# A change to a kernel

A Trainium2 kernel in raw Bass. Each change is traced through the code before it is run; then its result is given, and at the end why.

## The inputs

From the reference program:

~~~python
kernel_name = 'mk_xattn_seq_d2_seqx_r4_0f86f0'
~~~

The reference program's inputs, by name, type and shape:

~~~text
x: float32 [4, 512, 512]
ctx_2048: float32 [4, 64, 512]
mask_BxS2_bf1: bool [4, 64]
mask_BxS2_ik0: int32 [4, 64]
L0_xattn_ln1_w: float32 [512]
L0_xattn_ln1_b: float32 [512]
L0_xattn_q_w: float32 [512, 512]
L0_xattn_q_b: float32 [512]
L0_xattn_k_w: float32 [512, 512]
L0_xattn_k_b: float32 [512]
L0_xattn_v_w: float32 [512, 512]
L0_xattn_v_b: float32 [512]
L0_xattn_cproj_w: float32 [512, 512]
L0_xattn_cproj_b: float32 [512]
L0_xattn_ln2_w: float32 [512]
L0_xattn_ln2_b: float32 [512]
L0_xattn_fc_w: float32 [512, 2048]
L0_xattn_fc_b: float32 [2048]
L0_xattn_proj_w: float32 [2048, 512]
L0_xattn_proj_b: float32 [512]
L1_xattn_q_w: float32 [512, 512]
L1_xattn_q_b: float32 [512]
L1_xattn_kv_w: float32 [512, 1024]
L1_xattn_kv_b: float32 [1024]
L1_xattn_out_w: float32 [512, 512]
L1_xattn_out_b: float32 [512]
L1_xattn_postnorm_w: float32 [512]
L1_xattn_mlp_w1: float32 [512, 2048]
L1_xattn_mlp_b1: float32 [2048]
L1_xattn_mlp_w2: float32 [2048, 512]
L1_xattn_mlp_b2: float32 [512]
~~~

## The kernel

This version passes the check below. Parts that the changes do not touch are left out, as marked.

~~~python
from contextlib import ExitStack
import concourse.bass as bass
from concourse import mybir
F32 = mybir.dt.float32
F32R = mybir.dt.float32r
U8 = mybir.dt.uint8
I32 = mybir.dt.int32
ACT = mybir.ActivationFunctionType
ALU = mybir.AluOpType
AX_X = mybir.AxisListType.X
ds = bass.ds
P = 128
B, S, D = 4, 512, 512
C = 64
H, HD = 16, 32
INNER = 4 * D
KT = D // P
TT = S // P
HG = P // HD
G = H // HG
# ... lines 21 to 30 left out
ONE = 1
# ... lines 32 to 35 left out
        self.before = mlp_units
# ... lines 37 to 45 left out
EARLY = H - HG
# ... lines 47 to 81 left out
FIRST = ([f"nT{k}" for k in range(KT)] + ["nC", "nQ0", "nK0", "nKC0", "nQ1", "nK1", "nKC1"]
         + [f"nV{t}" for t in range(TT - 1)] + ["nR00"] + [f"nV{t}" for t in range(TT - 1, TT + 1)])
def first_max(t, part):
    at = 2 * t + part
    if t == TT - 1:
# ... lines 87 to 93 stand in the diff
    out = ["Q2"] + p(0) + ["Q3"] + n("T0") + p(1) + n("T1")
    out += n("T2") + p(2) + n("T3") + p(3) + n("Q0", "Q1")
    return out + ([f"O{t}" for t in range(TT)] if last else [])
FRONT, BODY, REAR = "front", "body", "rear"
UNITS0 = {FRONT: results0(True, False), BODY: results0(False, False), REAR: results0(False, True)}
USES0 = len(UNITS0[BODY])
BEGIN0 = {FRONT: len(FIRST0), BODY: len(FIRST0) + len(UNITS0[FRONT]) - USES0}
BEGIN0[REAR] = BEGIN0[BODY]
def use0(u, kind=None):
    return FIRST0.index(u) if kind is None else BEGIN0[kind] + UNITS0[kind].index(u)
def since(b, per, n):
    return b * per + ((max(n, 0) if isinstance(b, int) and b == 0 else n) + ONE)
# ... lines 106 to 108 left out
def use1(u, last=False, first=False):
    return FIRST.index(u) if first else len(FIRST) + BODIES1[last].index(u)
def split1(u, last=False, first=False):
# ... lines 112 to 127 left out
def at(base, b, per, n):
    return b * per + (base + max(n, 0) + ONE)
def program(nc, x, ctx, mask_bool, mask_int, w, x1, xm, x2, q_parts, k_parts, out):
    es = ExitStack()
    with es:
        def sb(name, shape, dt):
            return es.enter_context(nc.sbuf_tensor(name, shape, dt))
        started = []
        def sem(name):
            started.append(es.enter_context(nc.semaphore(name)))
            return started[-1]
        bank = [es.enter_context(nc.psum_tensor(f"bank{i}", [P, 512], F32)) for i in range(8)]
        W = sb("W", [P, 4, 2, KT, D], F32R)
        raw = sb("raw", [P, 2, D], F32)
        ident = sb("ident", [P, P], F32)
        cols = sb("cols", [P, 80], F32)
# ... lines 144 to 156 left out
        FA = sb("FA", [P, max(NF_ATT, NF_MLP)], F32)
# ... lines 158 to 164 left out
        nT = rows_[0:H // 2, :].rearrange("p (s a n) -> p s a n", s=2, a=2)
        zeros = rows_[H:H + 1, :].bitcast(F32)
        ones = rows_[33:34, :].bitcast(F32)
        pick = rows_[C:C + EARLY, :].bitcast(F32)
        pick_last = rows_[3 * HD:3 * HD + HG * TT, :].bitcast(F32)
# ... lines 170 to 175 left out
        VP = VP_.rearrange("p (t h n) -> p t h n", t=5, h=H)
# ... lines 177 to 194 left out
        xT0 = xT0_.rearrange("p (h k n) -> p h k n", h=2, k=KT)
# ... lines 196 to 202 left out
        hm_, mx_, sm_, rc_, tok0_, res0_, ex_, pn_, ct0_, wk_ = cut(FA, [
# ... lines 204 to 206 left out
        tok0 = tok0_.rearrange("p (t n) -> p t n", t=TT)
# ... lines 208 to 213 left out
        first_w = [t.rearrange("p (k n) -> p k n", k=KT) for t in (wk_, pn_, res0_, wk_)]
# ... lines 215 to 225 left out
        ident_ready = sem("ident_ready")
        par_loaded = sem("par_loaded")
        par_turned = sem("par_turned")
        consts = sem("consts")
# ... lines 230 to 264 left out
        raw_loaded = [es.enter_context(nc.semaphore(f"raw_loaded{i}")) for i in range(2)]
        w0_loaded = [sem(f"w0_loaded{i}") for i in range(4)]
        mask_loaded = sem("mask_loaded")
        zeroed = sem("zeroed")
        w0_hi = sem("w0_hi")
        w0_kv = sem("w0_kv")
        w0_qo = sem("w0_qo")
# ... lines 272 to 281 left out
        g_hi = sem("g_hi")
        g_lo = sem("g_lo")
# ... lines 284 to 299 stand in the diff
        mask2f = ex_[0:1, 576:576 + B * C]
        def tokens(t):
            return t.rearrange("b (t p) d -> p b t d", p=P)
        tok_loaded = sem("tok_loaded")
# ... lines 304 to 309 left out
        pb0_full = sem("pb0_full")
        pb0_free = sem("pb0_free")
# ... lines 312 to 317 stand in the diff
        q_hi_ready = sem("q_hi_ready")
        kh_ready = sem("kh_ready")
        kl_ready = sem("kl_ready")
        k_spread = sem("k_spread")
# ... lines 322 to 327 left out
        prob_ready = sem("prob_ready")
# ... lines 329 to 340 left out
        passed = sem("passed")
        def wait_apart(eng, *waits):
# ... lines 343 to 348 stand in the diff
            def inputs0(nb):
                sp.dma_start(tok0, tokens(x)[:, ds(nb, 1), :, :]).then_inc(tok_loaded, 16)
            def weights0(i):
# ... lines 352 to 375 stand in the diff
            def tokens_ahead(L, q):
                sp.dma_start(raws[L.index][q], tokens((x1, x2)[L.index])[:, q // 2, (q % 2) * HALF:(q % 2 + 1) * HALF, :])\
                    .then_inc(nt_loaded[q % 4], 16)
            def attention0():
                src, dst = tokens(x), tokens(x1)
                def residual(b, t):
                    sp.dma_start(res0[:, t:t + 1, :], src[:, ds(b, 1), t:t + 1, :]).then_inc(res_loaded, 16)
                def store(b, t):
# ... lines 384 to 390 stand in the diff
                            sp.wait_ge(pb0_free, since(b, USES0, use0(f"pO{t}", kind) + 1))
# ... lines 392 to 394 left out
                        if kind == REAR and t == 0:
                            wait_apart(sp, (w0_qo, 2 * KT + ONE))
                            for q in range(4):
                                tokens_ahead(LAYERS[0], q)
                    if kind == REAR:
                        for t in range(TT):
                            sp.wait_ge(pb0_free, since(b, USES0, use0(f"O{t}", kind) + 1))
                            store(b, t)
                sp.dma_start(brow[:, :], w["cproj_b"].partition_broadcast(P)).then_inc(brow_loaded, 16)
                sp.wait_ge(w0_qo, KT + ONE)
# ... lines 405 to 408 left out
            def inputs1(nb):
                sp.dma_start(tok, tokens(xm)[:, ds(nb, 1), :, :]).then_inc(x_loaded, 16)
                sp.dma_start(ctok, ctx[ds(nb, 1), :, :].rearrange("o c d -> (o c) d")).then_inc(c_loaded, 16)
            def attention1():
                src, dst = tokens(xm), tokens(x2)
# ... lines 414 to 437 left out
                def batch(b, last):
# ... lines 439 to 451 left out
                    for c in range(G):
# ... lines 453 to 459 left out
                        turned = max_turns(c, last)
# ... lines 461 to 536 left out
            def mlp(L):
# ... lines 538 to 544 left out
                dst = tokens((xm, out)[L.index])
# ... lines 546 to 583 left out
                sp.wait_ge(layer_stored[b], 32 + ONE)
        @block.gpsimd
# ... lines 586 to 597 stand in the diff
            pool.memset(VB_[:, :].bitcast(F32), 0.0).then_inc(zeroed, 1)
            pool.wait_ge(zeroed, 4 + ONE)
            for j in range(HG):
                pool.memset(HM[j * HD:(j + 1) * HD, j:j + 1], 1.0).then_inc(zeroed, 1)
            pool.wait_ge(zeroed, 4 + HG + ONE)
# ... lines 603 to 612 left out
            def load(srcs, u, before):
                if u == 0:
                    pool.wait_ge(w_lo, before + ONE)
                    pool.dma_start(raw[:, 0, :], srcs[0]).then_inc(raw_loaded[0], 16)
                if u + 1 < len(srcs):
                    if before + u:
                        pool.wait_ge(w_lo, before + u + ONE)
                    pool.dma_start(raw[:, (u + 1) % 2, :], srcs[u + 1]).then_inc(raw_loaded[(u + 1) % 2], 16)
# ... lines 621 to 624 left out
            def rows(m, k, c0=0):
# ... lines 626 to 647 left out
            def mlp_group_weights(L, g):
# ... lines 649 to 652 left out
                if g == 0 and L.index == 0:
                    pool.wait_ge(pb0_full, since(B - 1, USES0, use0("Q3", REAR) + 1))
                elif g == 0:
                    pool.wait_ge(pb_full, at(0, B - 1, USES, use1("KC3", True) + 1))
                elif g == 1 and L.index == 0:
                    pool.wait_ge(pb0_full, since(B - 1, USES0, use0("O3", REAR) + 1))
# ... lines 659 to 663 left out
                for u in range(2 * KT):
                    load(srcs, u, before)
                    s, k = slot + u // KT, u % KT
                    split([(W[:, s, 0, k, :], W[:, s, 1, k, :])], [raw[:, u % 2, :]], u, before)
                    yield
            def mlp_weights(L, start):
                for g in range(start, NGRP):
                    for _ in mlp_group_weights(L, g):
# ... lines 672 to 682 stand in the diff
                                HM.unsqueeze(2).to_broadcast([P, HG, C]), ALU.mult)
                        last.then_inc(k_spread, 1)
                def probs(b, c):
                    for u in (2 * c, 2 * c + 1):
                        pool.wait_ge(s0_inv, since(b, 2 * G, u + 1))
                        wait_apart(pool, (pt_full, since(b, 2 * G, 2 * c - 2)))
                        pool.tensor_tensor(pn[:, u % 4, :].rearrange("p (m n) -> p m n", m=8),
                                           ex[:, u % 2, :].rearrange("p (m n) -> p m n", m=8),
                                           rc[:, u % 2, :].unsqueeze(2).to_broadcast([P, 8, C]),
                                           ALU.mult).then_inc(prob_ready, 1)
                def residual(b, ago):
                    pool.wait_ge(res_loaded, since(b, 16 * TT, 16 * TT * (1 - ago)))
                    for t in range(TT):
                        pool.tensor_tensor(res0[:, t, :], res0[:, t, :], brow[:, :], ALU.add).then_inc(res_biased, 1)
# ... lines 697 to 722 left out
            def attention1():
                def batch(b, last):
                    more = mlp_group_weights(LAYERS[1], 0) if last else None
                    for n in range(BSTEP):
                        m, r = C if STEPS[n % NSTEP][1] == TT else P, n % PRING
                        if lo_by_pool(n):
                            wait_apart(pool, (p_exp, at(0, b, BSTEP, n + 1)))
                            pool.tensor_tensor(pl[0:m, r, :], pf[0:m, r, :], ph[0:m, r, :].bitcast(F32),
                                               ALU.subtract).then_inc(p_lo_pool, 1)
                        elif not hi_by_act(n):
                            wait_apart(pool, (p_exp, at(0, b, BSTEP, n + 1)), (pv_step, at(0, b, BSTEP, n - PRING + 1)))
                            pool.tensor_scalar(ph[0:m, r, :], pf[0:m, r, :], 1.0, 0.0,
                                               ALU.mult, ALU.add).then_inc(p_hi, 1)
# ... lines 736 to 738 left out
                        if t >= 0 and at_t == 2:
                            wait_apart(pool, (xres_loaded, at(0, b, 16, 16)))
                            pool.tensor_tensor(tok[:, t, :], tok[:, t, :], brow[:, :], ALU.add).then_inc(xres_biased, 1)
                    if last:
                        for _ in more:
                            pass
                pool.wait_ge(brow_loaded, 16 * 3 + ONE)
# ... lines 746 to 757 stand in the diff
            attention1()
            mlp_weights(LAYERS[1], 1)
        @block.scalar
        def _(act):
            def sqrt_mlp(L, nb):
                wait_apart(act, (var_ready, at(base(L, 1), nb, 1, 1)))
                act.activation(sdev[:, :], mv[:, :, 1], ACT.Sqrt,
                               bias=cols[:, NPAR + L.index:NPAR + L.index + 1]).then_inc(sd_ready, 1)
# ... lines 766 to 779 left out
            def attention0():
                def sqrt(nb):
                    act.wait_ge(var0_ready, at(0, nb, 1, 1))
                    act.activation(sdev[:, :], mv[:, :, 1], ACT.Sqrt, bias=cols[:, NPAR:NPAR + 1])\
                        .then_inc(sd0_ready, 1)
                def full(b, u, kind=None):
                    n = use0(u, kind)
# ... lines 787 to 793 stand in the diff
                    act.activation(xT0[:, 0, k, :], src[:, :], ACT.Copy).then_inc(in_hi, 1)
                def context(i):
                    src = full(0, f"C{i}")
# ... lines 797 to 803 stand in the diff
                def values(b, kind):
                    act.wait_ge(v_full, b + 1 + ONE)
                    if kind != FRONT:
                        act.wait_ge(o0_full, since(b, G, 0))
                    for i in range(2):
                        for a in range(PAIRS):
                            rows, o = slice(i * C, (i + 1) * C), (2 * a + i) * HD
# ... lines 811 to 814 left out
                def q_hi(b, u, kind, of):
                    c = int(u[-1])
                    src = full(b, u, kind)
                    act.wait_ge(s0_full, since(of, 2 * G, 2 * c - 2))
                    act.activation(qg[:, c % 2, 0, :], src[:, :], ACT.Identity, bias=par("q_b", c))\
                        .then_inc(q_hi_ready, 1)
# ... lines 821 to 834 left out
                def batch(b, kind):
# ... lines 836 to 859 left out
                    if kind != FRONT:
                        act.wait_ge(pb0_full, since(b, USES0, use0("pO3", kind) + 1))
# ... lines 862 to 871 left out
                    if ahead:
                        q_hi(b, "nQ1", kind, b + 1)
                    else:
                        o_hi_(b, 3)
                        turned_mlp(LAYERS[0], 0, 2, 2)
                        turned_mlp(LAYERS[0], 0, 3, 3)
                def weights_hi(i):
# ... lines 879 to 901 stand in the diff
                    batch(b, BODY)
                batch(B - 1, REAR)
            def attention1():
                def full(b, u, last, first):
                    n = use1(u, last, first)
                    act.wait_ge(pb_full, at(0, b, USES, n + 1))
                    return bank[n % 2]
                def hi(b, u, last=False, first=False):
# ... lines 910 to 917 left out
                    if kind[0] == "T":
                        dst, src = xT[:, 0, int(kind[1:]), :], src[:, :]
                    elif kind == "C":
                        dst, src = cT[:, 0, :, :], src[:, 0:KT * C].rearrange("p (k n) -> p k n", k=KT)
                    elif kind[0] == "V":
# ... lines 923 to 926 left out
                        dst, src = VP[0:m, t, :, 0:HD], src[0:m, :].rearrange("p (h d) -> p h d", h=H)
# ... lines 928 to 1043 left out
            act.wait_ge(consts, 2 + ONE)
# ... lines 1045 to 1049 left out
        def _(dve):
            own = [0]
            def link(ins):
                own[0] += 1
                ins.then_inc(dve_own, 1)
                dve.wait_ge(dve_own, own[0] + ONE)
            def norm0(nb):
# ... lines 1057 to 1064 stand in the diff
                for t in range(TT):
                    last = dve.bn_aggr(mv[:, t, :], stats[:, t, :])
# ... lines 1067 to 1075 left out
            def norm_stats(L, nb):
# ... lines 1077 to 1088 left out
                else:
                    op.then_inc(normed, 1)
                    dve.wait_ge(normed, before + 2 + ONE)
                    dve.tensor_tensor(sdev[:, :], mv[:, :, 0], mv[:, :, 0], ALU.mult).then_inc(normed, 1)
                    dve.wait_ge(normed, before + 3 + ONE)
                    dve.tensor_tensor(mv[:, :, 1], mv[:, :, 1], sdev[:, :], ALU.add).then_inc(var_ready, 1)
# ... lines 1095 to 1097 left out
            def norm_apply(L, q):
# ... lines 1099 to 1101 left out
                for t in range(HALF):
                    i = HALF * (q % 2) + t
                    dst, src = halves[q][:, t, :], raws[L.index][q][:, t, :]
                    if L.index == 0:
                        op = dve.tensor_scalar(dst, src, mv[:, i, 0:1], rstd[:, i:i + 1], ALU.subtract, ALU.mult)
                    else:
                        op = dve.tensor_scalar(dst, src, rstd[:, i:i + 1], None, ALU.mult)
                op.then_inc(normed, 1)
            def turned_mlp(L, nb, u, b3=3):
                k, where = 2 * (u % 2), slice((u // 2) * HALF * P, (u // 2 + 1) * HALF * P)
                wait_apart(dve, (y_hi, at(base(L, 4), nb, 4, u + 1)))
                split_lo(yT[:, nb, 1, k:k + 2, where], bank[b3][:, :].rearrange("p (k n) -> p k n", k=2),
# ... lines 1114 to 1119 stand in the diff
            dve.memset(cols[:, NPAR + 1:NPAR + 2], 1e-6).then_inc(consts, 1)
            dve.wait_ge(mask_loaded, 32 + ONE)
            link(dve.tensor_copy(maskf, maskr))
            link(dve.tensor_reduce(anyk[:, :], maskf.rearrange("p (b c) -> p b c", b=B), AX_X, ALU.max))
            link(dve.tensor_scalar(maskf[0:1, :], maskf[0:1, :], 1.0, BIG, ALU.subtract, ALU.mult))
            dve.tensor_copy(mask2f, mask2)
            link(dve.tensor_tensor(kbias[0:1, 0, :].rearrange("p (b c) -> p b c", b=B),
                                   maskf[0:1, :].rearrange("p (b c) -> p b c", b=B),
                                   anyk[0:1, :].unsqueeze(2).to_broadcast([1, B, C]), ALU.mult))
            link(dve.tensor_scalar(kbias[0:1, 1, :], mask2f, 0.0, -BIG, ALU.is_equal, ALU.mult))
            dve.tensor_scalar(anyk[:, :], anyk[:, :], float(SCALE0), None, ALU.mult)
# ... lines 1131 to 1147 stand in the diff
                    dve.wait_ge(c_hi, i + 1 + ONE)
# ... lines 1149 to 1164 stand in the diff
                        for a in range(PAIRS):
                            rows, o = slice(i * C, (i + 1) * C), (2 * a + i) * HD
                            last = dve.tensor_tensor(
                                VB[rows, 1, :, a, o:o + HD],
                                bank[6][0:C, :].rearrange("p (c n) -> p c n", c=G)[:, :, o:o + HD],
                                VB[rows, 0, :, a, o:o + HD].bitcast(F32), ALU.subtract)
                    last.then_inc(v_free, 1)
                def q_lo(of, u, kind=None):
                    c = int(u[-1])
                    dve.wait_ge(q_hi_ready, at(0, of, G, c + 1))
                    dve.scalar_tensor_tensor(out=qg[:, c % 2, 1, :], in0=bank[use0(u, kind) % 2][:, :],
                                             scalar=par("q_b", c), in1=qg[:, c % 2, 0, :].bitcast(F32),
                                             op0=ALU.add, op1=ALU.subtract).then_inc(pb0_free, 1)
                def less_max(b, c):
                    for u in (2 * c, 2 * c + 1):
                        s_ = bank[2 + u % 2][:, :].rearrange("p (m n) -> p m n", m=8)
                        dve.wait_ge(s0_full, since(b, 2 * G, u + 1))
                        dve.tensor_reduce(mx[:, u % 2, :], s_, AX_X, ALU.max).then_inc(s0_max, 1)
                        dve.wait_ge(s0_max, since(b, 2 * G, u + 1))
                        dve.wait_ge(prob_ready, since(b, 2 * G, u - 1))
                        dve.tensor_tensor(ex[:, u % 2, :].rearrange("p (m n) -> p m n", m=8), s_,
                                          mx[:, u % 2, :].unsqueeze(2).to_broadcast([P, 8, C]),
                                          ALU.subtract).then_inc(s0_less, 1)
                def inv_sum(b, c):
                    for u in (2 * c, 2 * c + 1):
                        dve.wait_ge(s0_exp, since(b, 2 * G, u + 1))
                        dve.tensor_reduce(sm[:, u % 2, :], ex[:, u % 2, :].rearrange("p (m n) -> p m n", m=8),
                                          AX_X, ALU.add).then_inc(s0_sum, 1)
                        dve.wait_ge(s0_sum, since(b, 2 * G, u + 1))
                        dve.reciprocal(rc[:, u % 2, :], sm[:, u % 2, :]).then_inc(s0_inv, 1)
# ... lines 1195 to 1209 left out
                def batch(b, kind):
# ... lines 1211 to 1264 left out
                    else:
                        o_lo_(b, 3)
                        turned_mlp(LAYERS[0], 0, 2, 2)
                        turned_mlp(LAYERS[0], 0, 3, 3)
                        for t in range(TT):
                            projected(b, t, f"O{t}", kind, 0)
                def weights_lo(i):
                    for k in range(KT):
                        dve.wait_ge(w0_hi, KT * (0, 2)[i] + k + 1 + ONE)
# ... lines 1274 to 1295 stand in the diff
                batch(B - 1, REAR)
            def attention1():
                def lo(b, u, last=False, first=False):
# ... lines 1299 to 1312 left out
                    elif kind[0] == "Q":
                        dve.scalar_tensor_tensor(out=qt[:, 1, :], in0=src[:, :], scalar=par("q_b1", int(kind[1:])),
                                                 in1=qt[:, 0, :].bitcast(F32), op0=ALU.add,
                                                 op1=ALU.subtract).then_inc(pb_free, 1)
                    else:
                        o, n = (S, C) if kind[1] == "C" else (0, S)
                        dve.scalar_tensor_tensor(out=kt[:, 1, o:o + n], in0=src[:, 0:n], scalar=par("k_b1", int(kind[-1])),
                                                 in1=kt[:, 0, o:o + n].bitcast(F32), op0=ALU.add,
                                                 op1=ALU.subtract).then_inc(pb_free, 1)
# ... lines 1322 to 1335 left out
                def batch(b, last):
# ... lines 1337 to 1350 left out
                    def inverse(q):
# ... lines 1352 to 1354 left out
                        part = s_early[:, q * P:(q + 1) * P]
# ... lines 1356 to 1463 left out
            def mlp(L):
                def batch(b, g, ahead):
# ... lines 1466 to 1499 left out
                    for t in range(TT):
# ... lines 1501 to 1504 left out
                        dve.tensor_tensor(a, bank[4 + t][:, :], a, ALU.add).then_inc(acc_added, 1)
# ... lines 1506 to 1513 left out
            mlp(LAYERS[1])
# ... lines 1515 to 1520 stand in the diff
                    wait_apart(pe, (normed, applied(L, 2 * nb + u // 2) + ONE))
# ... lines 1522 to 1529 left out
            def attention0():
                def free(b, u, kind=None):
                    n = use0(u, kind)
                    pe.wait_ge(pb0_free, since(b, USES0, n - 1))
                    return bank[n % 2]
# ... lines 1535 to 1544 stand in the diff
                    for k in range(KT):
                        last = pe.transpose(dst[:, k * P:(k + 1) * P], ctok0[:, i, k * P:(k + 1) * P], ident[:, :])
                    last.then_inc(pb0_full, 1)
# ... lines 1548 to 1554 stand in the diff
                                last = pe.matmul(dst[:, (c % 2) * B * C:(c % 2 + 1) * B * C],
# ... lines 1556 to 1562 stand in the diff
                        for a, d in HL:
                            last = pe.matmul(bank[6][0:C, :], cT0[:, a, k, b * C:(b + 1) * C], W[:, 2, d, k, :],
                                             start=(k == 0 and a == 0 and d == 0),
                                             stop=(k == KT - 1 and a == 1))
                    last.then_inc(v_full, 1)
# ... lines 1568 to 1575 stand in the diff
                            last = pe.matmul(dst[:, :], W[:, 0, a, k, c * P:(c + 1) * P], xT0[:, d, k, :],
                                             start=(k == 0 and a == 0 and d == 0),
                                             stop=(k == KT - 1 and a == 1))
# ... lines 1579 to 1586 stand in the diff
                            dst = bank[2 + u % 2][:, i * HG * C:(i + 1) * HG * C]
                            q = (2 * (u % 2) + i) * P
                            for a, d in HL:
                                pe.matmul(dst, qg[:, c % 2, a, q:q + P], KB[:, d, c, :],
# ... lines 1591 to 1614 left out
                def project(b, t, u, kind, ago):
                    if t == 0:
                        wait_apart(pe, (o0_lo, since(b, G, G - G * ago)))
                    dst = free(b, u, kind)
# ... lines 1619 to 1624 left out
                def batch(b, kind):
# ... lines 1626 to 1667 left out
                    if not ahead:
                        for u in (2, 3):
                            evacuated(LAYERS[0], 0, u - 1)
                            turn_mlp(LAYERS[0], 0, u, u)
                        for t in range(TT):
# ... lines 1673 to 1692 stand in the diff
                for b in range(1, B - 1):
                    batch(b, BODY)
                batch(B - 1, REAR)
            def attention1():
                U = LAYERS[1].before
                def free(b, u, last, first):
                    n = use1(u, last, first)
                    pe.wait_ge(pb_free, at(0, b, USES, n - 1))
                    return bank[n % 2]
                def project(b, u, part, parts, last=False, first=False):
# ... lines 1703 to 1705 left out
                    dst = free(b, u, last, first) if part == 0 else bank[n % 2]
# ... lines 1707 to 1751 left out
                def max_turn(b, u, nb, c, pair, last=False, first=False):
                    dst = free(b, u, last, first)
# ... lines 1754 to 1756 left out
                def batch(b, last):
# ... lines 1758 to 1779 left out
                    def output(t, ks):
                        dst = free(b, f"O{t}", last, False)
# ... lines 1782 to 1790 left out
                    def spread_inverse(k):
                        dst = free(b, f"B{k}", last, False)
# ... lines 1793 to 1801 left out
                    for c in range(G):
                        at_step = {s0 + part: (u, part, n) for s0, n, u in fillers(c, last) for part in range(n)}
                        turns = max_turns(c, last)
                        for i in range(NSTEP):
# ... lines 1806 to 1810 left out
                            if i in at_step:
                                u, part, n = at_step[i]
# ... lines 1813 to 1955 left out
~~~

## The check

Each version is built for the chip and then run in the instruction-level simulator with its race detector on. The run must end, and the outputs must be finite and agree with the reference within bounds. A version can fail by a data race, a semaphore race, a deadlock, NaN or inf, wrong values, a read of memory that it has not written, or a refusal by the build. The simulator fills memory that was never written with NaN and refuses most reads of bytes that still belong to an earlier tile. The race detector takes semaphore waits and drains, with what follows from them, as order. Queue order serves between TensorE's matmuls and transposes, except in the row-tile case below; on another engine it does not order a compute instruction's write after an earlier compute instruction's read, whatever the distance. It also counts as data races, when nothing orders them, two engines on one PSUM bank and 32-partition quadrant, reads included; two matmuls from different row tiles of one tiling mode into one bank and quadrant; and two Pool instructions in which different Q7 cores both read or both write the same 16 partitions, the cores being counted from each operand's start partition. A wait on an engine's compute instruction covers its earlier compute instructions. Most reads of SBUF or PSUM bytes last written under another tensor's name are refused, padding included.

## Change 1, to the kernel above

~~~diff
--- before.py
+++ after.py
@@ -87,7 +87,7 @@
         return range(10 + 3 * part, min(13 + 3 * part, NSTEP - SHIFT))
     return range((10 * at + 5) // 6, (10 * at + 15) // 6)
 BODIES1 = {False: results(False), True: results(True)}
-FIRST0 = ["C0", "C1", "T0", "K0", "T1", "K1", "T2", "T3", "Q0", "Q1"]
+FIRST0 = ["C0", "C1", "T0", "T1", "Q0", "Q1"]
 def results0(first, last):
     p = (lambda *ts: []) if first else (lambda *ts: [f"pO{t}" for t in ts])
     n = (lambda *us: []) if last else (lambda *us: [f"n{u}" for u in us])
@@ -284,16 +284,20 @@
         a_full = sem("a_full")
         acc_added = sem("acc_added")
         biased = sem("biased")
-        order = ["ln1_w", "ln1_b", "q_b", "v_b", "k_b", "ln2_w", "ln2_b", "fc_b",
-                 "q_b1", "k_b1", "v_b1", "post_w", "mlp_b1"]
+        order = ["ln1_w", "ln1_b", "q_b", "v_b", "k_b", "ln2_w", "ln2_b", "fc_b", "q_b1", "post_w", "mlp_b1"]
         col, at_row = {}, 0
         for name in order:
             col[name] = at_row
             at_row += (4 * D if name in ("fc_b", "mlp_b1") else D) // P
+        NROW = at_row
+        for name in ("k_b1", "v_b1"):
+            col[name] = at_row
+            at_row += D // P
         NPAR = at_row
         def par(name, k):
             return cols[:, col[name] + k:col[name] + k + 1]
-        par_rows = ex_[0:NPAR, 832:832 + P]
+        par_rows = ex_[0:NROW, 832:832 + P]
+        kv_rows = raw[0:G, 0, 0:2 * P].rearrange("p (n two) -> p two n", two=2)
         maskf = ex_[:, 0:B * C]
         maskr = ex_[:, 256:256 + B * C // 4].bitcast(U8)
         mask2 = ex_[0:1, 320:320 + B * C].bitcast(I32)
@@ -312,6 +316,11 @@
         y0_affine = sem("y0_affine")
         in_hi = sem("in_hi")
         c_hi = sem("c_hi")
+        tile_loaded = [sem(f"tile_loaded{t}") for t in range(TT)]
+        first_turned = sem("first_turned")
+        first_split = sem("first_split")
+        k_full = sem("k_full")
+        w0_q_hi = sem("w0_q_hi")
         v_full = sem("v_full")
         v_free = sem("v_free")
         v_hi = sem("v_hi")
@@ -343,6 +352,13 @@
             for sem_, v in waits:
                 eng.wait_ge(sem_, v)
             eng.sem_inc(passed, 1)
+        begun = es.enter_context(nc.semaphore("begun"))
+        def begin(eng, part):
+            for sem_ in started[part::3]:
+                if sem_ is not ident_ready:
+                    eng.sem_inc(sem_, ONE)
+            eng.sem_inc(begun, 1)
+            eng.wait_ge(begun, 3)
         block = es.enter_context(nc.Block())
         @block.sync
         def _(sp):
@@ -352,24 +368,11 @@
                 sp.dma_start(first_w[i],
                              w[("k_w", "v_w", "q_w", "cproj_w")[i]].rearrange("(k p) n -> p k n", p=P))\
                     .then_inc(w0_loaded[i], 16)
-            sp.dma_start(maskr, mask_bool.rearrange("b c -> (b c)").partition_broadcast(P))\
-                .then_inc(mask_loaded, 16)
-            sp.dma_start(mask2, mask_int.rearrange("(o b) c -> o (b c)", o=1)).then_inc(mask_loaded, 16)
-            inputs0(0)
+            for t in range(TT):
+                sp.dma_start(tok0[:, t:t + 1, :], tokens(x)[:, 0:1, t:t + 1, :]).then_inc(tile_loaded[t], 16)
             sp.dma_start(ctok0, ctx.rearrange("(i b) c d -> (b c) i d", b=B // PAIRS)).then_inc(ctx_loaded, 16)
-            for name in order:
-                rows = (4 * D if name in ("fc_b", "mlp_b1") else D) // P
-                if name in ("k_b1", "v_b1"):
-                    two = w["kv_b"].rearrange("(c n two) -> two c n", n=P, two=2)
-                    with nc.allow_non_contiguous_dma(reason="kv_b interleaves k and v"):
-                        sp.dma_start(par_rows[col[name]:col[name] + rows, :],
-                                     two[int(name == "v_b1")]).then_inc(par_loaded, 16)
-                else:
-                    sp.dma_start(par_rows[col[name]:col[name] + rows, :],
-                                 w[name].rearrange("(c n) -> c n", n=P)).then_inc(par_loaded, 16)
-                if name == "ln2_b":
-                    weights0(0)
             weights0(2)
+            weights0(0)
             weights0(1)
             sp.wait_ge(w0_kv, KT + ONE)
             weights0(3)
@@ -384,7 +387,7 @@
                     sp.dma_start(dst[:, ds(b, 1), t:t + 1, :], res0[:, t:t + 1, :]).then_inc(stored, 16)
                 def batch(b, kind):
                     if kind != REAR:
-                        wait_apart(sp, (pb0_full, since(b, USES0, BEGIN0[kind] - 2)))
+                        wait_apart(sp, (pb0_full, since(b, USES0, BEGIN0[kind] - (1 if kind == FRONT else 2))))
                         inputs0(b + 1)
                     for t in range(TT):
                         if kind != FRONT:
@@ -586,12 +589,10 @@
         def _(pool):
             pool.sem_inc(ident_ready, ONE)
             pool.memset(ident[:], 0.0).then_inc(ident_ready, 1)
-            for sem_ in started:
-                if sem_ is not ident_ready:
-                    pool.sem_inc(sem_, ONE)
             pool.wait_ge(ident_ready, 1 + ONE)
             pool.affine_select(out=ident[:], in_=ident[:], compare_op=ALU.not_equal, fill=1.0,
                                base=0, pattern=[[-1, P]], channel_multiplier=1).then_inc(ident_ready, 1)
+            begin(pool, 0)
             pool.memset(KM_[:, :].bitcast(F32), 0.0).then_inc(zeroed, 1)
             pool.memset(HM, 0.0).then_inc(zeroed, 1)
             pool.memset(first_[:, :].bitcast(F32), 0.0).then_inc(zeroed, 1)
@@ -672,11 +673,12 @@
                         pass
             def attention0():
                 def spread(nb, b):
-                    pool.wait_ge(kl_ready, 1 + ONE)
                     if b is not None:
                         pool.wait_ge(s0_full, since(b, 2 * G, 2 * G))
-                    for h in range(2):
-                        for c in range(G):
+                    for c in range(G):
+                        if c % 2 == 0:
+                            pool.wait_ge(kl_ready, c // 2 + 1 + ONE)
+                        for h in range(2):
                             last = pool.tensor_tensor(
                                 KB[:, h, c, :].rearrange("p (j n) -> p j n", j=HG),
                                 kk[:, h, c, nb * C:(nb + 1) * C].bitcast(F32).unsqueeze(1).to_broadcast([P, HG, C]),
@@ -746,12 +748,21 @@
                 with pool.Fori(0, B - 1) as b:
                     batch(b, False)
                 batch(B - 1, True)
+            def weights_q():
+                pool.wait_ge(w0_loaded[2], 16 + ONE)
+                for k in range(KT):
+                    pool.tensor_scalar(W[:, 0, 0, k, :], first_w[2][:, k, :], 1.0, 0.0,
+                                       ALU.mult, ALU.add).then_inc(w0_q_hi, 1)
+                for k in range(KT):
+                    pool.wait_ge(w0_q_hi, k + 1 + ONE)
+                    pool.tensor_tensor(W[:, 0, 1, k, :], first_w[2][:, k, :],
+                                       W[:, 0, 0, k, :].bitcast(F32), ALU.subtract).then_inc(w0_qo, 1)
             def weights_lo(i):
                 for k in range(KT):
-                    pool.wait_ge(w0_hi, KT * (1, 3)[i] + k + 1 + ONE)
-                    pool.tensor_tensor(W[:, (0, 3)[i], 1, k, :], first_w[2 + i][:, k, :],
-                                       W[:, (0, 3)[i], 0, k, :].bitcast(F32), ALU.subtract).then_inc(w0_qo, 1)
-            weights_lo(0)
+                    pool.wait_ge(w0_hi, KT * 2 + k + 1 + ONE)
+                    pool.tensor_tensor(W[:, 3, 1, k, :], first_w[3][:, k, :],
+                                       W[:, 3, 0, k, :].bitcast(F32), ALU.subtract).then_inc(w0_qo, 1)
+            weights_q()
             attention0()
             mlp_weights(LAYERS[0], 1)
             attention_weights(LAYERS[1])
@@ -787,7 +798,11 @@
                     act.wait_ge(pb0_full, since(b, USES0, n + 1))
                     return bank[n % 2]
                 def turned(nb, b, k, kind=None):
-                    src = full(b, f"T{k}" if kind is None else f"nT{k}", kind)
+                    if kind is None and k > 1:
+                        act.wait_ge(first_turned, k - 1 + ONE)
+                        src = bank[k]
+                    else:
+                        src = full(b, f"T{k}" if kind is None else f"nT{k}", kind)
                     act.activation(src[:, :], src[:, :], ACT.Identity, bias=par("ln1_b", k),
                                    scale=par("ln1_w", k)).then_inc(y0_affine, 1)
                     act.wait_ge(y0_affine, at(0, nb, KT, k + 1))
@@ -797,7 +812,8 @@
                     act.activation(cT0[:, 0, :, i * P:(i + 1) * P], src[:, :].rearrange("p (k n) -> p k n", k=KT),
                                    ACT.Copy).then_inc(c_hi, 1)
                 def keys_hi(i):
-                    src = full(0, f"K{i}")
+                    act.wait_ge(k_full, i + 1 + ONE)
+                    src = bank[4 + i]
                     for c in (2 * i, 2 * i + 1):
                         act.activation(kk[:, 0, c, :], src[:, (c % 2) * B * C:(c % 2 + 1) * B * C], ACT.Identity,
                                        bias=par("k_b", c)).then_inc(kh_ready, 1)
@@ -879,23 +895,35 @@
                     act.wait_ge(w0_loaded[i], 16 + ONE)
                     for k in range(KT):
                         act.activation(W[:, (1, 2, 0, 3)[i], 0, k, :], first_w[i][:, k, :], ACT.Copy).then_inc(w0_hi, 1)
+                act.dma_start(maskr, mask_bool.rearrange("b c -> (b c)").partition_broadcast(P))\
+                    .then_inc(mask_loaded, 16)
+                act.dma_start(mask2, mask_int.rearrange("(o b) c -> o (b c)", o=1)).then_inc(mask_loaded, 16)
+                for name in order:
+                    rows = (4 * D if name in ("fc_b", "mlp_b1") else D) // P
+                    act.dma_start(par_rows[col[name]:col[name] + rows, :],
+                                  w[name].rearrange("(c n) -> c n", n=P)).then_inc(par_loaded, 16)
+                act.dma_start(kv_rows.rearrange("p two n -> p n two"),
+                              w["kv_b"].rearrange("(c n two) -> c n two", n=P, two=2)).then_inc(par_loaded, 16)
+                act.wait_ge(begun, 3)
+                act.wait_ge(consts, 2 + ONE)
+                act.activation(cols[:, NPAR + 3:NPAR + 4], cols[:, NPAR:NPAR + 1], ACT.Sqrt)
+                sqrt(0)
                 context(0)
                 context(1)
-                sqrt(0)
-                weights_hi(0)
                 act.wait_ge(consts, 3 + ONE)
                 turned(0, 0, 0)
-                keys_hi(0)
                 turned(0, 0, 1)
-                keys_hi(1)
-                weights_hi(2)
+                weights_hi(0)
                 turned(0, 0, 2)
                 turned(0, 0, 3)
+                act.activation(cols[:, NPAR + 3:NPAR + 4], cols[:, NPAR:NPAR + 1], ACT.Exp)
+                keys_hi(0)
                 q_hi(0, "Q0", None, 0)
-                q_hi(0, "Q1", None, 0)
                 weights_hi(1)
+                keys_hi(1)
                 act.wait_ge(zeroed, 4 + ONE)
                 exp(0, 0)
+                q_hi(0, "Q1", None, 0)
                 weights_hi(3)
                 batch(0, FRONT)
                 for b in range(1, B - 1):
@@ -1057,8 +1085,11 @@
                 norm0_stats(nb)
                 norm0_apply(nb)
             def norm0_stats(nb):
-                dve.wait_ge(tok_loaded, at(0, nb, 16, 16))
+                if nb:
+                    dve.wait_ge(tok_loaded, at(0, nb - 1, 16, 16))
                 for t in range(TT):
+                    if nb == 0:
+                        dve.wait_ge(tile_loaded[t], 16 + ONE)
                     last = dve.bn_stats(stats[:, t, :], tok0[:, t, :])
                 last.then_inc(tok_normed, 1)
                 wait_apart(dve, (tok_normed, at(0, nb, 3, 1)))
@@ -1114,6 +1145,7 @@
                          yT[:, nb, 0, k:k + 2, where], y_ready)
             def split_lo(dst, src, hi, sem_):
                 dve.tensor_tensor(dst, src, hi.bitcast(F32), ALU.subtract).then_inc(sem_, 1)
+            begin(dve, 2)
             dve.memset(rows_[0:HD, :].bitcast(F32), 0.0)
             link(dve.memset(rows_[HD:2 * HD, :].bitcast(F32), 1.0))
             dve.memset(cols[:, NPAR:NPAR + 1], 1e-5).then_inc(consts, 1)
@@ -1131,17 +1163,21 @@
             norm0(0)
             dve.wait_ge(par_turned, 1 + ONE)
             link(dve.tensor_copy(cols[:, 0:NPAR], bank[7][:, 0:NPAR]))
-            dve.wait_ge(ident_ready, 2 + ONE)
-            dve.tensor_copy(pick.rearrange("p (h n) -> p h n", h=H),
-                            ident[C:C + EARLY, C:C + H].unsqueeze(2).to_broadcast([EARLY, H, HD]))
-            corner = slice(3 * HD, 3 * HD + HG * TT)
-            link(dve.tensor_copy(pick_last.rearrange("p (t j n) -> p t j n", t=TT, j=HG),
-                                 ident[corner, corner].rearrange("p (j t) -> p t j", t=TT)
-                                 .unsqueeze(3).to_broadcast([HG * TT, TT, HG, HD])))
             dve.memset(cols[:, NPAR + 2:NPAR + 3], 0.0).then_inc(consts, 1)
+            def picks():
+                dve.wait_ge(ident_ready, 2 + ONE)
+                dve.tensor_copy(pick.rearrange("p (h n) -> p h n", h=H),
+                                ident[C:C + EARLY, C:C + H].unsqueeze(2).to_broadcast([EARLY, H, HD]))
+                corner = slice(3 * HD, 3 * HD + HG * TT)
+                link(dve.tensor_copy(pick_last.rearrange("p (t j n) -> p t j n", t=TT, j=HG),
+                                     ident[corner, corner].rearrange("p (j t) -> p t j", t=TT)
+                                     .unsqueeze(3).to_broadcast([HG * TT, TT, HG, HD])))
             def attention0():
                 def turned(nb, k, u, kind=None):
                     dve.wait_ge(in_hi, at(0, nb, KT, k + 1))
+                    if kind is None and k > 1:
+                        split_lo(xT0[:, 1, k, :], bank[k][:, :], xT0[:, 0, k, :], first_split)
+                        return
                     split_lo(xT0[:, 1, k, :], bank[use0(u, kind) % 2][:, :], xT0[:, 0, k, :], pb0_free)
                 def context(i):
                     part = slice(i * P, (i + 1) * P)
@@ -1149,16 +1185,13 @@
                     split_lo(cT0[:, 1, :, part], bank[use0(f"C{i}") % 2][:, :].rearrange("p (k n) -> p k n", k=KT),
                              cT0[:, 0, :, part], pb0_free)
                 def keys(i):
-                    src = bank[use0(f"K{i}") % 2]
+                    src = bank[4 + i]
                     dve.wait_ge(kh_ready, 2 * i + 2 + ONE)
                     for c in (2 * i, 2 * i + 1):
                         last = dve.scalar_tensor_tensor(
                             out=kk[:, 1, c, :], in0=src[:, (c % 2) * B * C:(c % 2 + 1) * B * C],
                             scalar=par("k_b", c), in1=kk[:, 0, c, :].bitcast(F32), op0=ALU.add, op1=ALU.subtract)
-                    last.then_inc(pb0_free, 1)
-                    if i == 1:
-                        dve.wait_ge(pb0_free, use0("K1") + 1 + ONE)
-                        dve.sem_inc(kl_ready, 1)
+                    last.then_inc(kl_ready, 1)
                 def values(b, kind):
                     dve.wait_ge(v_hi, at(0, b, 1, 1))
                     for i in range(2):
@@ -1274,22 +1307,23 @@
                         split_lo(W[:, 1 + i, 1, k, :], first_w[i][:, k, :], W[:, 1 + i, 0, k, :], w0_kv)
                 context(0)
                 context(1)
-                weights_lo(0)
+                picks()
+                turned(0, 0, "T0")
                 dve.wait_ge(zeroed, 5 + HG + ONE)
                 dve.tensor_copy(KM_[0:1, :].rearrange("p (b j n) -> p b j n", b=B, j=HG),
                                 kbias[0:1, 0, :].bitcast(F32).rearrange("p (b n) -> p b n", b=B)
                                 .unsqueeze(2).to_broadcast([1, B, HG, C])).then_inc(consts, 1)
-                turned(0, 0, "T0")
-                keys(0)
                 turned(0, 1, "T1")
-                keys(1)
+                weights_lo(0)
                 turned(0, 2, "T2")
                 turned(0, 3, "T3")
+                keys(0)
                 q_lo(0, "Q0")
+                keys(1)
+                less_max(0, 0)
                 q_lo(0, "Q1")
+                inv_sum(0, 0)
                 weights_lo(1)
-                less_max(0, 0)
-                inv_sum(0, 0)
                 batch(0, FRONT)
                 for b in range(1, B - 1):
                     batch(b, BODY)
@@ -1515,6 +1549,8 @@
         @block.tensor
         def _(pe):
             HL = ((0, 0), (0, 1), (1, 0))
+            begin(pe, 1)
+            pe.wait_ge(ident_ready, 2 + ONE)
             pe.wait_ge(ident_ready, 2 + ONE)
             def turn_mlp(L, nb, u, b3=3):
                 if u % 2 == 0:
@@ -1535,10 +1571,11 @@
                 def turn_tokens(nb, b, k, u, kind=None):
                     if k == 0:
                         wait_apart(pe, (tok_normed, at(0, nb, 3, 3)))
-                    dst = free(b, u, kind)
+                    apart = kind is None and k > 1
+                    dst = bank[k] if apart else free(b, u, kind)
                     for t in range(TT):
                         last = pe.transpose(dst[:, t * P:(t + 1) * P], tok0[:, t, k * P:(k + 1) * P], ident[:, :])
-                    last.then_inc(pb0_full, 1)
+                    last.then_inc(first_turned if apart else pb0_full, 1)
                 def context(i):
                     pe.wait_ge(ctx_loaded, 16 + ONE)
                     dst = free(0, f"C{i}")
@@ -1548,7 +1585,7 @@
                 def keys(i):
                     if i == 0:
                         wait_apart(pe, (pb0_free, use0("C1") + 1 + ONE))
-                    dst = free(0, f"K{i}")
+                    dst = bank[4 + i]
                     for c in (2 * i, 2 * i + 1):
                         for k in range(KT):
                             for a, d in HL:
@@ -1556,7 +1593,7 @@
                                                  W[:, 1, a, k, c * P:(c + 1) * P], cT0[:, d, k, :],
                                                  start=(k == 0 and a == 0 and d == 0),
                                                  stop=(k == KT - 1 and a == 1))
-                    last.then_inc(pb0_full, 1)
+                    last.then_inc(k_full, 1)
                 def values(b, kind):
                     pe.wait_ge(o0_lo, since(b, G, -1))
                     for k in range(KT):
@@ -1568,8 +1605,10 @@
                 def q_proj(b, u, kind=None):
                     c = int(u[-1])
                     if c == 0:
-                        t3 = "T3" if kind is None else "nT3"
-                        wait_apart(pe, (pb0_free, since(b, USES0, use0(t3, kind) + 1)))
+                        if kind is None:
+                            wait_apart(pe, (pb0_free, use0("T1") + 1 + ONE), (first_split, 2 + ONE))
+                        else:
+                            wait_apart(pe, (pb0_free, since(b, USES0, use0("nT3", kind) + 1)))
                     dst = free(b, u, kind)
                     for k in range(KT):
                         for a, d in HL:
@@ -1579,8 +1618,7 @@
                     last.then_inc(pb0_full, 1)
                 def scores(b, c, q_done):
                     wait_apart(pe, (pb0_free, q_done))
-                    if c == 0:
-                        wait_apart(pe, (k_spread, at(0, b, 2, 2)))
+                    wait_apart(pe, (k_spread, at(0, b, G, c + 1)))
                     for u in (2 * c, 2 * c + 1):
                         pe.wait_ge(s0_less, since(b, 2 * G, u - 1))
                         for i in range(2):
@@ -1673,20 +1711,21 @@
                             project(b, t, f"O{t}", kind, 0)
                 context(0)
                 context(1)
-                pe.wait_ge(par_loaded, 16 * len(order) + ONE)
-                pe.transpose(bank[7][:, 0:NPAR], par_rows, ident[0:NPAR, 0:NPAR]).then_inc(par_turned, 1)
-                turn_tokens(0, 0, 0, "T0")
+                pe.wait_ge(par_loaded, 16 * (len(order) + 1) + ONE)
+                pe.transpose(bank[7][:, 0:NROW], par_rows, ident[0:NROW, 0:NROW])
+                for i in range(2):
+                    last = pe.transpose(bank[7][:, NROW + G * i:NROW + G * (i + 1)], kv_rows[:, i, :], ident[0:G, 0:G])
+                last.then_inc(par_turned, 1)
+                for k in range(KT):
+                    turn_tokens(0, 0, k, f"T{k}")
                 pe.wait_ge(w0_kv, KT + ONE)
                 keys(0)
-                turn_tokens(0, 0, 1, "T1")
-                keys(1)
-                turn_tokens(0, 0, 2, "T2")
-                turn_tokens(0, 0, 3, "T3")
                 pe.wait_ge(w0_qo, KT + ONE)
                 q_proj(0, "Q0")
-                q_proj(0, "Q1")
+                keys(1)
                 pe.wait_ge(consts, 4 + ONE)
                 scores(0, 0, use0("Q0") + 1 + ONE)
+                q_proj(0, "Q1")
                 pe.wait_ge(w0_kv, 2 * KT + ONE)
                 batch(0, FRONT)
                 pe.wait_ge(w0_qo, 2 * KT + ONE)
~~~

### Trace

1. Hunks in order.
   - FIRST0 drops K0, K1, T2, T3, leaving six uses of banks 0/1.
   - The parameter order splits kv_b off into `kv_rows` in `raw`.
   - New semaphores: `tile_loaded`, `first_turned`, `first_split`, `k_full`, `w0_q_hi`, `begun`.
   - `begin` spreads the ONE increments over three engines.
   - SP loads x per tile; mask and parameter DMAs move to ACT.
   - The SP `inputs0` wait becomes BEGIN0-1 for FRONT.
   - Pool: `spread` per c, `weights_q`, `weights_lo` for cproj only.
   - ACT: T2/T3 from banks 2/3, keys from banks 4/5, two scratch activations, new start order.
   - DVE: tile waits, `picks`, keys, new start order.
   - PE: kv transposes, new start order, per-c `k_spread` waits.

2. Parameters. NROW = 9*4 + 2*16 = 68, NPAR = 76, and `cols` has 80 columns, so `NPAR+3` = 79 fits. `kv_rows` is raw[0:4, 0, 0:256], and kv_b has 4*128*2 elements. Even entries go to columns 68..71 (k_b1) and odd ones to 72..75 (v_b1), as `two[int(name == "v_b1")]` had it. Eleven DMAs plus one give `16 * (len(order) + 1) + ONE`. All 76 columns of bank 7 are written before `par_turned`. Pool's first printed refill of `raw` in `mlp_group_weights` for layer 0 comes after the Q3 wait on `pb0_full`, an increment PE issues after these transposes. This closes.

3. `begin`. Could a wait be met by DMA increments before the ONE arrives? Pool, PE and DVE each pass `begun >= 3` before their real work, and ACT waits for it after issuing its DMAs. SP's first wait, `w0_kv, KT + ONE`, needs four DVE increments, which follow DVE's `begin`. Waits such as `mask_loaded, 32 + ONE` need every contributor. `started[part::3]` with parts 0, 1, 2 covers each semaphore once. `ident_ready` is raised by Pool alone. This closes.

4. Token loads. `tok_loaded` now starts with batch 1: `at(0, nb - 1, 16, 16)` is 17 for nb=1 and 33 for nb=2. Batch 0 uses four semaphores, each at 17. SP overwrites `tok0` after `since(0, USES0, 5)`, that is C0, C1, T0, T1, Q0 full. PE issues Q0 after the T3 transposes, so their reads are covered.

5. Banks at the start. C0/C1 use banks 0/1, T0/T1 use 0/1, T2/T3 use 2/3, Q0/Q1 use 0/1 and the keys use 4/5. Can Q0 enter bank 0 early? `q_proj` waits for `pb0_free` T1 (value 5) and `first_split` 2, which also frees banks 2/3 for `scores(0, 0)`. Q1 needs `pb0_free` 4+ONE, reached by C0, C1, T0, T1. DVE `keys(1)` reads bank 5 before `less_max(0, 0)`, so work behind `prob_ready` follows it.

6. `spread`. `last.then_inc(k_spread, 1)` now stands inside the c loop, giving 4 per batch. `scores` waits `at(0, b, G, c + 1)`: 2 for c=0 and 5 for c=3 of batch 0, ONE included. `kl_ready` is raised once per pair, and c=0 and c=2 wait for 1 and 2. This matches.

7. `weights_q` on Pool reads first_w[2] (`res0_`) for hi and lo, with each lo after its hi. SP's wait `w0_qo, KT + ONE` covers these reads before residual loads. PE's `w0_qo` wait implies both parts of W slot 0.

8. `w0_hi` counts. ACT now runs `weights_hi(0)`, `(1)`, `(3)`, giving 1..4, 5..8, 9..12. Pool's cproj wait, `KT * 2 + k + 1`, fits 9..12. DVE's `weights_lo` keeps `KT * (0, 2)[i] + k + 1`, so for the v weights it waits for 9..12, the cproj copies. Is that a deadlock? `weights_hi(3)` needs w0_loaded[3], which SP issues after `w0_kv` reaches KT from `weights_lo(0)`. ACT reaches it after `exp(0, 0)` and `q_hi` Q1, which need `less_max(0, 0)` and PE's Q1, both issued before DVE's `weights_lo(1)`. There is no cycle. The v-weight hi copies precede the cproj ones on ACT, so the lo values are covered too. DVE merely reads v_w later than necessary.

9. When may first_w[1] be overwritten? `first_w = [... for t in (wk_, pn_, res0_, wk_)]` puts v_w in `pn_`, [P, 4*512]. Pool's `probs` writes `pn[:, u % 4, :]`; the line forming `pn` is left out, but it is evidently the view of the `pn_` cut, four slots of 512. Its waits for b=0, c=0 are `s0_inv` at u+1+ONE (2, then 3) and `pt_full` at since(0, 8, -2) = ONE, already met.

10. Before the change DVE ran `weights_lo(1)`, `less_max(0, 0)`, `inv_sum(0, 0)`. The v_w reads thus preceded the `s0_inv` increments on DVE, and a wait on those increments covered the reads. Now the order is `less_max(0, 0)`, `q_lo(0, "Q1")`, `inv_sum(0, 0)`, `weights_lo(1)`. The `s0_inv` increments come first, and the reads `split_lo(W[:, 1 + i, 1, k, :], first_w[i][:, k, :], ...)` for i=1 come after them.

11. Does another wait put Pool's write after those reads? The reads raise `w0_kv` 5..8. That value is waited for by PE before `batch(0, FRONT)`, but Pool's `probs` does not wait for it. `pt_full` for c=0 needs nothing from PE. ACT's own read of v_w is safe, since `weights_hi(1)` precedes `exp(0, 0)` and so `s0_exp` and `s0_inv`; DVE's lo read has no such chain. Pool's batch lines are left out, so the exact place of `probs(0, 0)` is not visible. It must finish before `less_max(0, 1)`, whose u=2 and u=3 wait for `prob_ready` 1 and 2; a cproj step before it would wait only for `w0_hi`, which the DVE reads also just wait for.

12. Consequence. After `s0_inv` reaches 2, Pool may write pn slot 0, the bytes of first_w[1][:, 0, :], while DVE still waits for `w0_hi` 9+ONE or is reading. Slot 1 pairs likewise with k=1. The Trainium skill's architecture page says engines run in parallel and synchronize only through semaphores, so DVE's later read and Pool's write have no order. The data could also give a wrong lo part of v_w, but the detector sees the unordered pair regardless of timing.

13. Remaining places. The Sqrt and Exp scratch writes go to column 79, which DVE's copy of 0:76 does not touch. The consts counts are 1, 2, 3 and 4, matching PE's `consts, 4 + ONE`. `weights0(3)` into `wk_` waits for `w0_kv` KT, after the k_w reads. These close.

14. Ranking. Counts, banks and start-up close. The fault is `weights_lo(1)` moved behind `inv_sum(0, 0)`, which removes the order between DVE's read of v_w in `pn_` and Pool's first `probs` write. The forecast is a data race on `pn_`, with wrong values as a possible by-product; the one reservation is an unseen Pool wait.

Verdict before the run: it fails with a data race (chance of passing: 10 in 100).

### Result

The version failed with a data race.

~~~text
RaceCondition: Single-core race (core 0)
READ(FA) without proper synchronization with prior op WRITE(FA) which is Pool instruction #33, but this READ is only synchronized with Pool instructions through #26.
Prior Instruction I-929 :  PL TensorTensor out=[dt.float32@FA_set+5184:[[10432, 128], [1, 512]]] in=[dt.float32@FA_set+4160:[[10432, 128], [1, 512]], dt.float32@FA_set+48:[[10432, 128], [1, 8], [0, 64]]] op=AluOpType.mult  update:S[prob_ready]++1
Current Instruction I-4910 : DVE TensorTensor wait:S[w0_hi]>=10 out=[dt.float32r@W_set+10240:[[16384, 128], [1, 512]]] in=[dt.float32@FA_set+5184:[[10432, 128], [1, 512]], dt.float32@W_set+8192:[[16384, 128], [1, 512]]] op=AluOpType.subtract  update:S[w0_kv]++1
~~~

## Trying a fix

Steps 10 and 12 found this fault: Pool #33 writes the 512 columns at `FA_set+5184` under `prob_ready`, and DVE I-4910, `w0_hi` >= 10, reads them unordered. A repair must put `weights_lo(1)` ahead of `inv_sum(0, 0)`; step 8's late `w0_hi` count is corrected with it.

~~~diff
--- before.py
+++ after.py
@@ -1304,5 +1304,5 @@
                 def weights_lo(i):
                     for k in range(KT):
-                        dve.wait_ge(w0_hi, KT * (0, 2)[i] + k + 1 + ONE)
+                        dve.wait_ge(w0_hi, KT * i + k + 1 + ONE)
                         split_lo(W[:, 1 + i, 1, k, :], first_w[i][:, k, :], W[:, 1 + i, 0, k, :], w0_kv)
                 context(0)
@@ -1323,6 +1323,6 @@
                 less_max(0, 0)
                 q_lo(0, "Q1")
+                weights_lo(1)
                 inv_sum(0, 0)
-                weights_lo(1)
                 batch(0, FRONT)
                 for b in range(1, B - 1):
~~~

Pool's first `probs` write waits for `s0_inv`, whose increments now follow all four reads of `first_w[1]` on DVE, so the pair is ordered. The v copies are the fifth to eighth increments of `w0_hi`, matching waits 6 to 9, and ACT issues them before `exp(0, 0)`, so no cycle arises. The risk is a second race in the new start order or in left-out batch lines that the first one hid. Chance of passing: 80 in 100.

The patched version passed the check.

The run confirms that the order now holds in the simulator; the patched version was not run on a chip. The patch cures the fault. It gives up part of the new order: `inv_sum(0, 0)` again stands behind the four v_w subtractions. With the corrected count, they could also stand before `less_max(0, 0)`. The word "must" in the plan was too strict: a wait in Pool for `w0_kv` at `2 * KT + ONE` before its first `probs` write would order the pair as well. No run tested the move or the new count alone. By the code the move makes the order; the new count alone would leave the reads behind the `s0_inv` increments, and so leave the race.

## Why change 1 failed

In the passing kernel `weights_lo(1)` stood before `less_max(0, 0)` and `inv_sum(0, 0)`, so Pool's wait on `s0_inv` covered its reads. The deciding rule, from the Trainium skill's architecture page, is that engines synchronize only through semaphores. The result on a chip could be wrong too: where Pool's write lands first, the low part of v_w is computed from probabilities.

The trace in hindsight. The forecast was right. Step 10 decided it, and step 8 had already found the index that delays the read.

No deciding step needed correction: steps 8, 10 and 12 hold.

Steps 9 and 11 rested on left-out lines: the view `pn` and the place of `probs(0, 0)` on Pool. The message settles what mattered: the write lands on the bytes that DVE reads, and no Pool wait held it back until after that read. The doubt about an unseen Pool wait is thereby closed. The patched version passed, so no second fault showed.

To carry over. When a start-up sequence is reordered and a buffer is reused under two names, check which later increment on the reading engine used to cover its reads, and recount every cumulative wait whose producers changed order.
